# A change to a kernel

A Trainium2 kernel in raw Bass. Each change is traced through the code before it is run; then its result is given, and at the end why.

## The inputs

From the reference program:

~~~python
kernel_name = 'mk_metaformer_d4_conv_nchw256_r4_1cf09a'
~~~

The reference program's inputs, by name, type and shape:

~~~text
x: float32 [16, 64, 16, 16]
L0_conv_conv_up_w: float32 [32, 64, 3, 3]
L0_conv_conv_up_b: float32 [32]
L0_conv_centroids: float32 [32, 64]
L0_conv_upfc_w: float32 [64, 2048]
L0_conv_upfc_b: float32 [64]
L0_conv_t1_w: float32 [64, 128, 1, 1]
L0_conv_t1_b: float32 [64]
L0_conv_t2_w: float32 [64, 64, 1, 1]
L0_conv_t2_b: float32 [64]
L0_ffn_attention_mask: float32 [8, 1, 1, 1024]
L0_ffn_wr: float32 [64, 1]
L0_ffn_br: float32 [1]
L0_ffn_w1: float32 [64, 256]
L0_ffn_b1: float32 [256]
L0_ffn_w2: float32 [256, 64]
L0_ffn_b2: float32 [64]
L1_conv_w1: float32 [32, 64]
L1_conv_w2: float32 [64, 32]
L1_conv_w_enc: float32 [1, 64]
L1_conv_b_enc: float32 [1]
L1_ffn_gate_w: float32 [64, 16]
L1_ffn_gate_b: float32 [16]
L1_ffn_w1: float32 [16, 64, 128]
L1_ffn_w2: float32 [16, 64, 128]
L1_ffn_w3: float32 [16, 128, 64]
L2_conv_wq: float32 [128, 64]
L2_conv_wdw: float32 [64, 1, 3, 3]
L2_conv_wpw: float32 [256, 64]
L2_conv_wout: float32 [64, 128]
L2_conv_bout: float32 [64]
L2_ffn_Wr: float32 [64, 8]
L2_ffn_br: float32 [8]
L2_ffn_ln_g: float32 [8, 64]
L2_ffn_ln_b: float32 [8, 64]
L2_ffn_W1: float32 [8, 64, 256]
L2_ffn_b1: float32 [8, 256]
L2_ffn_W2: float32 [8, 256, 64]
L2_ffn_b2: float32 [8, 64]
L3_conv_w: float32 [64, 64, 3, 3]
L3_ffn_Wr: float32 [64, 8]
L3_ffn_br: float32 [8]
L3_ffn_W1: float32 [8, 64, 128]
L3_ffn_b1: float32 [8, 128]
L3_ffn_W2: float32 [8, 128, 64]
L3_ffn_b2: float32 [8, 64]
L3_ffn_gamma: float32 [64]
L3_ffn_beta: float32 [64]
~~~

## The kernel

This version passes the check below. Parts that the changes do not touch are left out, as marked.

~~~python
from contextlib import ExitStack, contextmanager
import concourse.bass as bass
from concourse import mybir
F32 = mybir.dt.float32
F32R = mybir.dt.float32r
I32 = mybir.dt.int32
ALU = mybir.AluOpType
ACT = mybir.ActivationFunctionType
X_AXIS = mybir.AxisListType.X
P = 128
B, C, H, W = 16, 64, 16, 16
PIX = H * W
TOK = B * PIX
NT = TOK // P
G = 4
TG = NT // G
BG = B // G
QG = BG // 2
CHUNK = 512
NCHUNK = TOK // CHUNK
PADW = W + 2
# ... lines 22 to 26 left out
E2, H2 = 8, 256
E3, H3 = 8, 128
HEADS, DH = 8, 16
INNER = HEADS * DH
def build(nc, a, out):
    ctx = ExitStack()
    with ctx:
# ... lines 34 to 45 left out
        def sb(name, shape, dt=F32, region="all"):
            size = 4
            for d in shape[1:]:
                size *= d
            at = BASE[region] + used[region]
            used[region] += (size + 31) // 32 * 32
            assert used[region] <= SIZE[region], (name, region, used[region])
            place[name] = at
            return nc.alloc_sbuf_tensor_at(name, shape, dt, offset=at)
# ... lines 55 to 64 left out
        def signals(*counts):
            made = {}
            for total, names in counts:
                for name in names.split():
                    handle, base = free.pop(0) if free else (sem(name), 0)
                    made[name] = Signal(handle, base)
                    made[name].total = total
                    made[name].lead = 0
            return made
        def retire(made):
            free.extend((x.sem, x.base + x.total) for name, x in made.items() if name[0] != "x")
        ps = ctx.enter_context(nc.psum_tensor("ps", [P, 8, 512], F32))
        ident = sb("ident", [P, P])
        ones = sb("ones", [P, P])
        neghalf = sb("neghalf", [P, NT])
        eps_c = sb("eps_c", [P, 4])
        band = sb("band", [P, 4])
        X = sb("X", [P, NT, C])
        XIN = sb("XIN", [P, B // 2, PIX])
        U = sb("U", [P, NT, C])
        Y = XIN[:, :, :].rearrange("p q s -> p (q s)").rearrange("p (t c) -> p t c", c=C)
        tok_tmp = [sb(f"tok_tmp{i}", [P, TG, C]) for i in range(2)]
        tok_split = [sb(f"tok_split{i}", [P, TG, 2, C], F32R) for i in range(2)]
        tokT = sb("tokT", [P, TOK], F32R)
        ST = sb("ST", [P, NT, 6])
        mean2x = sb("mean2x", [P, NT])
# ... lines 91 to 93 left out
        var = sb("var", [P, NT])
        vpe = sb("vpe", [P, NT])
        rstd = sb("rstd", [P, NT])
        nmean = sb("nmean", [P, NT])
        nmr = sb("nmr", [P, NT])
        n2 = sb("n2", [P, NT])
        n2b = sb("n2b", [P, NT])
        n2c = sb("n2c", [P, NT])
        rn = sb("rn", [P, NT])
# ... lines 103 to 178 left out
        r8 = [sb(f"r8{i}", [P, NT], region="mid") for i in range(8)]
# ... lines 180 to 192 left out
        wq_raw = sb("wq_raw", [INNER, C])
        wq_t = sb("wq_t", [P, INNER], region="mid")
        wq = sb("wq", [P, 2, INNER], F32R)
        wkv_raw = sb("wkv_raw", [INNER, 2, C])
        wkv = sb("wkv", [P, 2, INNER], region="mid")
        wo_raw = sb("wo_raw", [C, INNER])
        wo = sb("wo", [INNER, C], region="mid")
        b_o = sb("b_o", [P, C])
# ... lines 201 to 207 left out
        q_exp_buf = sb("q_exp_buf", [P, TG, INNER], region="late")
        qr = [sb(f"qr{i}", [P, TG * HEADS], region="late") for i in range(3)]
        q_T = sb("q_T", [INNER, TOK], region="late")
        kv_in = [sb(f"kv_in{i}", [P, CHUNK], region="late") for i in range(2)]
        k_exp = hid_buf[0:2]
        k_tok = [sb(f"k_tok{i}", [P, 4, INNER], region="late") for i in range(2)]
        v_tok = [sb(f"v_tok{i}", [P, 4, INNER], region="late") for i in range(2)]
        nkm = sb("nkm", [P, B], region="mid")
        ksum = sb("ksum", [P, B], region="mid")
        rks = sb("rks", [P, B], region="mid")
        CTX = sb("CTX", [INNER, B, INNER], region="late")
# ... lines 219 to 225 stand in the diff
        lnb = sb("lnb", [C, E2])
        b1_raw = sb("b1_raw", [2 * E2, P])
        b1_6 = sb("b1_6", [P, 2 * E2])
        b1_t = sb("b1_t", [P, 2 * E2])
        b2_6 = sb("b2_6", [P, E2 // 2])
        w1_raw = sb("w1_raw", [P, E2, H2], region="mid")
# ... lines 232 to 243 left out
        conv_copy = [sb(f"conv_copy{i}", [P, CHUNK], region="last") for i in range(2)]
# ... lines 245 to 255 left out
        im = [sb(f"im{i}", [B, E3], region="last") for i in range(8)]
        i1 = [sb(f"i1_{i}", [B, 1], region="last") for i in range(4)]
# ... lines 258 to 269 left out
        w1_pick = [sb(f"w1_pick{i}", [P, 2, H3], F32R, region="last") for i in range(8)]
        w2_pick = [sb(f"w2_pick{i}", [P, C], region="last") for i in range(8)]
        gelu_buf = [hid_buf[i // 2][:, (i % 2) * PIX:(i % 2 + 1) * PIX] for i in range(8)]
        sum_copy = [sb(f"sum_copy{i}", [P, PIX], region="last") for i in range(2)]
# ... lines 274 to 294 left out
        vlink, plink = vchain.link, pchain.link
        def bc(ap, n):
            return ap.unsqueeze(2).to_broadcast([ap.shape[0], ap.shape[1], n])
        def bcm(ap, n):
            return ap.unsqueeze(1).to_broadcast([ap.shape[0], n, ap.shape[1]])
# ... lines 300 to 307 left out
        def wwait(eng, key):
            eng.wait_ge(w_loaded[key][0], w_loaded[key][1])
# ... lines 310 to 337 left out
        s_cu, s_t, s_fc = [[sem(f"w_{part}_{step}") for step in ("ps", "copied", "split")] for part in ("cu", "t", "fc")]
# ... lines 339 to 367 left out
        def w0_scalar(act):
            act.wait_ge(s_cu[0], 1)
            src = ps[0:C, 0, 0:9 * K0].rearrange("p (t k) -> p t k", k=K0)
# ... lines 371 to 378 left out
            act.activation(centT[:, :], ps[0:C, 1, 3 * C:3 * C + K0], ACT.Copy).then_inc(s_t[1], 1)
        def fc_scalar(act):
            act.wait_ge(s_fc[0], 1)
            act.activation(fcT[:, :, :].rearrange("p j c -> p (j c)"), ps[:, 2:4, :].rearrange("p a b -> p (a b)"),
                           ACT.Copy).then_inc(s_fc[1], 1)
# ... lines 384 to 395 left out
        def ln_stats(dve, g, src, ready):
            t0, t1_ = g * TG, (g + 1) * TG
            for t in range(TG):
                last = dve.bn_stats(ST[:, t0 + t, :], src[:, t, :])
            vlink(last)
            st = ST[:, t0:t1_, :]
            dve.tensor_tensor(mean2x[:, t0:t1_], st[:, :, 1], st[:, :, 4], ALU.add)
            dve.tensor_tensor(mean_diff[:, t0:t1_], st[:, :, 1], st[:, :, 4], ALU.subtract)
            vlink(dve.tensor_tensor(m2_sum[:, t0:t1_], st[:, :, 2], st[:, :, 5], ALU.add))
            vlink(dve.scalar_tensor_tensor(m2_between[:, t0:t1_], mean_diff[:, t0:t1_], 0.25, mean_diff[:, t0:t1_], ALU.mult, ALU.mult))
            dve.scalar_tensor_tensor(var[:, t0:t1_], m2_sum[:, t0:t1_], 1.0 / C, m2_between[:, t0:t1_], ALU.mult,
                                     ALU.add).then_inc(ready.sem, 1)
        def ln_stats_of(dve, g, x_sem, var_sem, per=1):
            dve.wait_ge(*x_sem(per * (g + 1)))
            ln_stats(dve, g, X[:, g * TG:(g + 1) * TG, :], var_sem)
            dve.wait_ge(*var_sem(g + 1))
        def ln_rstd(pool, g, eps, ready, done):
            t0, t1_ = g * TG, (g + 1) * TG
            pool.wait_ge(*ready(g + 1))
            pool.tensor_tensor(nmean[:, t0:t1_], mean2x[:, t0:t1_], neghalf[:, t0:t1_], ALU.mult)
# ... lines 416 to 421 stand in the diff
                tt = g * TG + t
                last = act.activation(U[:, tt, :] if dst is None else dst[:, t, :], src[:, tt, :], ACT.Identity,
                                      bias=nmr[:, tt:tt + 1], scale=rstd[:, tt:tt + 1])
            last.then_inc(u_sem.sem, 1)
        STEPS = 6
        STEPS_AT = {9: (0,), 10: (1,), 11: (2, 3, 4), 13: (5,)}
        def chunk_stats(dve, i, src, ready, step):
# ... lines 429 to 438 left out
            else:
                vlink(dve.scalar_tensor_tensor(m2_between[:, sl], mean_diff[:, sl], 0.25, mean_diff[:, sl], ALU.mult, ALU.mult))
                dve.scalar_tensor_tensor(var[:, sl], m2_sum[:, sl], 1.0 / C, m2_between[:, sl], ALU.mult, ALU.add).then_inc(ready.sem, 1)
        def chunk_rstd(pool, i, eps, ready, done):
            sl = slice(4 * i, 4 * i + 4)
            pool.wait_ge(*ready(i + 1))
# ... lines 445 to 447 left out
            pool.tensor_tensor(nmr[:, sl], nmean[:, sl], rstd[:, sl], ALU.mult).then_inc(done.sem, 1)
        def chunk_norm(act, i, rstd_sem, u_sem, src=X, dst=U):
            act.wait_ge(*rstd_sem(i + 1))
# ... lines 451 to 453 left out
            last.then_inc(u_sem.sem, 1)
        def chunk_splits(dve, u_sem, fs_sem, ps_sem, groups):
            for g in groups:
                dve.wait_ge(*u_sem(2 * g + 2))
                if g >= 2:
                    dve.wait_ge(*ps_sem(2 * (g - 1)))
                split(dve, tok_split[g % 2], U[:, g * TG:(g + 1) * TG, :], fs_sem)
        def ln_norm_vector(dve, g, rstd_sem, u_sem, src=X, dst=None, by_dve=TG // 2):
            if by_dve:
                dve.wait_ge(*rstd_sem(g + 1))
            for t in range(by_dve):
                tt = g * TG + t
                last = dve.tensor_scalar(U[:, tt, :] if dst is None else dst[:, t, :], src[:, tt, :], rstd[:, tt:tt + 1],
                                         nmr[:, tt:tt + 1], ALU.mult, ALU.add)
            if by_dve:
                vlink(last)
            dve.wait_ge(*u_sem(g + 1))
        def ln_center(dve, g, src, dst):
            return dve.scalar_tensor_tensor(dst, bc(mean2x[:, g * TG:(g + 1) * TG], C), -0.5, src, ALU.mult, ALU.add)
        def split(dve, us, u, ready):
            vlink(dve.tensor_copy(us[:, :, 0, :], u))
            dve.tensor_tensor(us[:, :, 1, :], u, us[:, :, 0, :].bitcast(F32), ALU.subtract).then_inc(ready.sem, 1)
# ... lines 476 to 481 left out
        def to_padded(act, bank, xp, qi, done, extra_wait=None):
            v = ps[:, bank, :].rearrange("p (h r y x) -> p h r y x", h=2, r=2, x=W)
            for half in range(2):
                dst = xp[:, 2 * qi:2 * qi + 2, :].rearrange("p r (y x) -> p r y x", x=PADW)
# ... lines 486 to 501 left out
        def c0_vector(dve):
            dve.memset(b_cu[K0:C, :], 0.0).then_inc(s["consts"], 1)
            dve.wait_ge(s["consts"], NCONST)
            def stats(g):
                dve.wait_ge(s["xt_done"], g + 1)
                src = X[:, g * TG:(g + 1) * TG, :]
                ln_stats(dve, g, src, m["c0_var"])
            def norm(g):
                sl = slice(g * TG, (g + 1) * TG)
                src = X[:, sl, :]
# ... lines 512 to 631 left out
        def u_vector(dve):
            e0, e1, e2 = [x[:, :, :] for x in clus]
# ... lines 634 to 738 left out
        def t_vector(dve):
            wwait(dve, "b_t2")
            def hs(j):
# ... lines 742 to 744 left out
            def fin(g):
# ... lines 746 to 749 left out
                dve.tensor_tensor(mlp_out[g % 2][:, :, :], ps[:, 4 + g % 2, :].rearrange("p (t c) -> p t c", c=C),
                                  bcm(b_t2[:, :], TG), ALU.add).then_inc(m["t_o"].sem, 1)
# ... lines 752 to 775 left out
        def ln_pool(pool, eps, var_sem, rstd_sem):
            for g in range(G):
                ln_rstd(pool, g, eps, var_sem, rstd_sem)
        def ln_vector(dve, rstd_sem, u_sem, fs_sem, ps_sem, extra=None, by_dve=TG // 2):
            for g in range(G):
                sl = slice(g * TG, (g + 1) * TG)
                ln_norm_vector(dve, g, rstd_sem, u_sem, by_dve=by_dve)
                if g >= 2:
                    dve.wait_ge(*ps_sem(2 * (g - 1)))
# ... lines 785 to 791 stand in the diff
                    pe.wait_ge(*ft_sem(2 * g))
                else:
# ... lines 794 to 808 stand in the diff
                if g == 0:
                    for sem_, v in first_wait:
                        act.wait_ge(*sem_(v))
                for j in (2 * g, 2 * g + 1):
                    act.wait_ge(*ps_sem(j + 1))
                    if sums is None:
                        act.activation(tokT[:, j * CHUNK:(j + 1) * CHUNK], ps[:, j % 2, :], ACT.Copy).then_inc(ft_sem.sem, 1)
                        continue
                    for r in range(2):
                        src, dst = [x.rearrange("p (h r s) -> p r h s", h=2, r=2)[:, r, :, :]
                                    for x in (ps[:, j % 2, :], tokT[:, j * CHUNK:(j + 1) * CHUNK])]
                        last = act.activation(dst, src, ACT.Copy, accum_out=sums[:, 2 * j + r:2 * j + r + 1])
                    last.then_inc(ft_sem.sem, 1)
        def f_pool(pool):
            ln_pool(pool, 1e-5, m["f_var"], m["f_rstd"])
            for g in range(G):
                sl = slice(g * TG, (g + 1) * TG)
                pool.wait_ge(*m["f_fs"](g + 1))
                pool.tensor_tensor(X[:, sl, :], X[:, sl, :], U[:, sl, :], ALU.add).then_inc(m["f_u"].sem, 1)
        YB = (6, 5, 6, 5)
# ... lines 829 to 864 left out
        def f_scalar(act):
# ... lines 866 to 868 left out
            def gelu(j):
                for hc in range(2):
# ... lines 871 to 873 left out
                    act.activation(ffn_hid[j % 4][:, hc, :], ps[:, HID0[j % 2] + hc, :], ACT.Gelu_apprx_tanh,
                                   bias=b_f1[:, hc:hc + 1]).then_inc(m["f_h"].sem, 1)
# ... lines 876 to 890 left out
        def f_tensor(pe):
# ... lines 892 to 923 left out
                last.then_inc(m["f_y_ps"].sem, 1)
            def back(g):
# ... lines 926 to 928 left out
                for t in range(4):
                    dst = ps[:, YB[g], :].rearrange("p (j t c) -> p t j c", j=2, c=C)[:, t, :, :]
# ... lines 931 to 1006 left out
                dve.tensor_tensor(X[:, sl, :], X[:, sl, :], xc, ALU.add).then_inc(m["x3"].sem, 1)
                ln_stats_of(dve, g, m["x3"], e1["var"])
        def v_scalar(act):
# ... lines 1010 to 1013 left out
            act.activation(ba[0][:, :, :].rearrange("p b k -> p (b k)"), ps[0:C, 1, 0:C], ACT.Sigmoid,
                           bias=b_enc[:, :]).then_inc(m["v_a"].sem, 1)
            act.wait_ge(*m["v_s_ps"](1))
            act.activation(sg[:, :], ps[0:C, 3, 0:B], ACT.Sigmoid).then_inc(m["v_s"].sem, 1)
# ... lines 1018 to 1052 left out
        def router_tensor(pe, g, w2, ne, bank, done):
            for t in range(g * TG, (g + 1) * TG):
                at = t * 2 * ne
                last = pe.matmul(ps[:, bank + at // 512, at % 512:at % 512 + 2 * ne], tokT[:, t * P:(t + 1) * P],
                                 w2[:, :, :].rearrange("p h e -> p (h e)"), start=True, stop=True)
            last.then_inc(done.sem, 1)
# ... lines 1059 to 1063 left out
            last.then_inc(mm["dt_ps"].sem, 1)
        def router_logits(dve, mm, rts, half, ne, bias, bank, rescale=None):
# ... lines 1066 to 1075 left out
            dve.tensor_tensor(rt[1], rt[0], bc(r[0], ne), ALU.subtract).then_inc(mm["sub"].sem, 1)
# ... lines 1077 to 1106 left out
                dve.tensor_tensor(rt[5], rt[4], rt[7], ALU.add).then_inc(mm["top"].sem, 1)
# ... lines 1108 to 1110 left out
            act.activation(rts[half][2], rts[half][1], ACT.Exp).then_inc(mm["exp"].sem, 1)
# ... lines 1112 to 1123 left out
        def router_load(sp, mm, ne, i, landed):
            pairs = ne // 4
            dram = disp_dram[0 if ne == E1 else 1]
            for k in range(2):
                if i >= 1:
                    sp.wait_ge(*mm["w"](2 + (i - 1) * 2 * pairs + (k + 1) * pairs))
                for r in range(2):
                    src = dram[i, r * 2 * pairs + k * pairs:r * 2 * pairs + (k + 1) * pairs, :]
                    sp.dma_start(disp_all[r * C:(r + 1) * C, k, 0:pairs, :],
                                 src.unsqueeze(0).to_broadcast([C, pairs, CHUNK])).then_inc(landed[k], 16)
# ... lines 1134 to 1157 left out
        EXPERT1 = [t // 2 + PAIRS1 * (t % 2) for t in range(E1)]
        e1 = signals((G, "var rstd fs xu"), (2, "dt_ps dt sub exp top"), (G, "lg_ps"), (NCHUNK, "ft_ps ft x"), (N1, "h_ps h2_ps"),
                     (2 + N1, "act m1"), (4 + NCHUNK * PAIRS1, "o_ps"), (2 + NCHUNK * PAIRS1, "w"),
# ... lines 1161 to 1167 stand in the diff
        def e1_sync(sp):
            for h in range(2):
# ... lines 1170 to 1175 left out
        def e1_weights_vector(dve):
            dve.wait_ge(s["consts"], NCONST)
            wwait(dve, "gw")
            vlink(dve.tensor_copy(gw2[:, 0, :], gw[:, :]))
            dve.tensor_tensor(gw2[:, 1, :], gw[:, :], gw2[:, 0, :].bitcast(F32), ALU.subtract).then_inc(s_gw, 1)
        def e1_weights_scalar(act, step):
            k, i = step // 4, step % 4
            if step == 0:
                wwait(act, "w12")
            act.activation(w12[:, 0, k, 4 * i:4 * i + 4, :], w12_raw[:, k, 4 * i:4 * i + 4, :], ACT.Copy).then_inc(s_w12h, 1)
# ... lines 1186 to 1192 left out
        def e1_pool(pool):
            ln_pool(pool, 1e-5, e1["var"], e1["rstd"])
            hmask_pool(pool)
            def between(i, p):
                if i == 0 or (i == 1 and p == 1):
                    e = (PAIRS1 - 1) * i + p - 1
                    pool.wait_ge(*prep["hi"](e + 1))
                    pool.tensor_tensor(w1_6[:, 1, e, :], w1_whole[:, 1, e, :], w1_6[:, 0, e, :].bitcast(F32),
                                       ALU.subtract).then_inc(prep["lo"].sem, 1)
# ... lines 1202 to 1209 left out
        def experts_add(dve, mm, i):
            dve.wait_ge(*mm["ta"](i + 2))
            xs = X[:, bass.ts(i, 4), :]
            dve.tensor_tensor(xs, xs, out_sum[:, :, :], ALU.add).then_inc(mm["x"].sem, 1)
        def experts_finish(dve, mm, i):
# ... lines 1215 to 1258 stand in the diff
                vlink(dve.tensor_tensor(dw_lo[:, :], dw_raw[:, :], dw_hi[:, :].bitcast(F32), ALU.subtract))
                dve.tensor_tensor(wq[:, 1, :], wq_t[:, :], wq[:, 0, :].bitcast(F32), ALU.subtract)
                dve.tensor_tensor(gw2_6[:, 1, :], gw_6[:, :], gw2_6[:, 0, :].bitcast(F32), ALU.subtract)
# ... lines 1262 to 1264 left out
                last.then_inc(prep["att"].sem, 1)
        def prep_scalar(act, e):
            f = e // 2
            if e == 0:
                act.wait_ge(*prep["ln"](1))
                wwait(act, "e2w1")
            if e % 2 == 0:
                act.activation(w1_whole[:, 1, f, :], w1_raw[:, f, :], ACT.Copy, scale=lng[:, f:f + 1])
            else:
                act.activation(w1_6[:, 0, f, :], w1_raw[:, f, :], ACT.Copy, scale=lng[:, f:f + 1]).then_inc(prep["hi"].sem, 1)
        def e1_vector(dve):
# ... lines 1276 to 1321 left out
            chunk_splits(dve, m["d_u"], m["d_fs"], m["d_ft_ps"], (0, 1))
            experts_finish(dve, mm, NCHUNK - 1)
            for step in range(STEPS):
# ... lines 1325 to 1331 stand in the diff
            def chunk(i, prev, second=False):
                for e in range(E1):
# ... lines 1334 to 1349 left out
        def e1_tensor(pe):
# ... lines 1351 to 1353 left out
            pe.wait_ge(*m["x3"](G))
            ln_tensor(pe, mm["fs"], mm["ft_ps"], mm["ft"], then=lambda g: router_tensor(pe, g, gw2, E1, 6, mm["lg_ps"]))
            def hidden(i, e):
                for k in range(2):
                    pe.wait_ge(*mm[("act", "m1")[k]](i * E1 + (e + 1)))
                    for part in range(2):
                        last = pe.matmul(ps[:, 2 * k + e % 2, :], w12[:, part, k, EXPERT1[e], :], tokT[:, bass.ts(i, CHUNK)],
# ... lines 1361 to 1373 stand in the diff
                    pe.wait_ge(*mm["w"](i * PAIRS1 + (p + 1)))
                    for f in range(2):
# ... lines 1376 to 1399 left out
            for i in range(1, NCHUNK):
                chunk(i, i - 1)
# ... lines 1402 to 1408 stand in the diff
        def d_sync(sp):
            wdma(sp, "datt", wq_raw[:, :], a["L2_conv_wq"])
            wdma(sp, "datt", wkv_raw[:, :, :], a["L2_conv_wpw"].rearrange("(k p) c -> p k c", p=INNER))
            wdma(sp, "datt", wo_raw[:, :], a["L2_conv_wout"])
            for h in range(2):
                wdma(sp, "datt", dw_raw[h * C:(h + 1) * C, :], a["L2_conv_wdw"].rearrange("c i h w -> c (i h w)"))
            wdma(sp, "datt", b_o[:, :], a["L2_conv_bout"].unsqueeze(0).to_broadcast([P, C]))
        def hmask_pool(pool):
            pool.memset(hmask[:, :], 1.0).then_inc(m["d_hm"].sem, 1)
            hv = hmask[:, :].rearrange("p (h e) -> p h e", e=DH)
            pool.wait_ge(*m["d_hm"](1))
            pool.affine_select(out=hv, in_=hv, compare_op=ALU.is_ge, fill=0.0, base=0, pattern=[[-DH, HEADS], [0, DH]],
                               channel_multiplier=1).then_inc(m["d_hm"].sem, 1)
            pool.wait_ge(*m["d_hm"](2))
            pool.affine_select(out=hv, in_=hv, compare_op=ALU.is_ge, fill=0.0, base=DH - 1, pattern=[[DH, HEADS], [0, DH]],
                               channel_multiplier=-1).then_inc(m["d_hm"].sem, 1)
        ROUND = 1.5 * 2 ** 23
        def quantise(dve, step):
            if step == 0:
                wwait(dve, "cw")
# ... lines 1429 to 1455 left out
                vlink(dve.tensor_scalar(cw_q1, cw_q[:, :], 7.0, -7.0, ALU.min, ALU.max))
                vlink(dve.tensor_scalar(cw_q[:, :], cw_q1, amax[3][:, :], None, ALU.mult))
# ... lines 1458 to 1467 stand in the diff
                for j in range(2):
                    dve.wait_ge(*m["d_ql_ps"](2 * g + j + 1))
# ... lines 1470 to 1472 left out
                for j in range(2):
                    dve.tensor_tensor(q_logit[:, 4 * j:4 * j + 4, :].rearrange("p t (h d) -> p (t h) d", d=DH),
                                      ps[:, 2 + j, :].rearrange("p (t d) -> p t d", d=DH),
                                      bc(qr[0][:, j * 32:(j + 1) * 32], DH), ALU.subtract).then_inc(m["d_ql"].sem, 1)
            def q_norm(g):
                dve.wait_ge(*m["d_qe"](g + 1))
# ... lines 1479 to 1482 left out
                dve.tensor_tensor(qe, qe, bc(qr[1][:, :], DH), ALU.mult).then_inc(m["d_qn"].sem, 1)
# ... lines 1484 to 1496 left out
            for j in range(NCHUNK):
# ... lines 1498 to 1501 left out
                if j < 2:
                    chunk_splits(dve, m["d_u"], m["d_fs"], m["d_ft_ps"], (2 + j,))
# ... lines 1504 to 1507 left out
                quantise(dve, j)
            ctx_out(NCHUNK - 1)
# ... lines 1510 to 1523 stand in the diff
                    act.wait_ge(*m["d_cv_ps"](2 * (g - 1)))
                for j in range(2):
                    act.wait_ge(*m["d_ft_ps"](2 * g + j + 1))
                    act.activation(tokT[:, (2 * g + j) * CHUNK:(2 * g + j + 1) * CHUNK], ps[:, j, :], ACT.Copy)
                    to_padded(act, j, padded_img[g % 2], j, m["d_xp"])
            def q_exp(g):
# ... lines 1530 to 1532 left out
                act.activation(q_exp_buf[:, :, :].rearrange("p t c -> p (t c)"), q_logit[:, :, :].rearrange("p t c -> p (t c)"),
                               ACT.Exp).then_inc(m["d_qe"].sem, 1)
            def q_move(g):
                for j in range(2):
                    act.wait_ge(*m["d_qt_ps"](2 * g + j + 1))
                    act.activation(q_T[:, (2 * g + j) * CHUNK:(2 * g + j + 1) * CHUNK], ps[:, j, :], ACT.Copy).then_inc(m["d_qt"].sem, 1)
            def kd(j):
# ... lines 1540 to 1542 left out
                act.activation(kv_in[j % 2][:, :], ps[:, 4, :], ACT.Copy).then_inc(m["d_kd"].sem, 1)
            def kexp(j):
# ... lines 1545 to 1547 left out
                act.activation(v_tok[j % 2][:, :, :].rearrange("p t c -> p (t c)"), ps[:, 6, :], ACT.Copy).then_inc(m["d_v"].sem, 1)
                act.wait_ge(*m["d_km"](j + 1))
                for r in range(2):
                    b = 2 * j + r
                    last = act.activation(k_exp[j % 2][:, r * PIX:(r + 1) * PIX], ps[:, 5, r * PIX:(r + 1) * PIX], ACT.Exp,
                                          bias=nkm[:, b:b + 1], accum_out=ksum[:, b:b + 1])
                last.then_inc(m["d_ke"].sem, 1)
            def kt(j):
                act.wait_ge(*m["d_kt_ps"](j + 1))
                act.activation(k_tok[j % 2][:, :, :].rearrange("p t c -> p (t c)"), ps[:, 7, :], ACT.Copy).then_inc(m["d_kt"].sem, 1)
# ... lines 1558 to 1571 left out
            wwait(act, "datt")
            for j in range(NCHUNK):
                act.wait_ge(*m["d_o_ps"](j + 1))
# ... lines 1575 to 1583 stand in the diff
            def tr(g):
                pe.wait_ge(*m["d_fs"](g + 1))
                if g >= 1:
                    pe.wait_ge(*m["d_xp"](2 * g))
                transpose_tiles(pe, tok_split[g % 2], (0, 1), m["d_ft_ps"])
# ... lines 1589 to 1609 left out
            def kv(j):
                pe.wait_ge(*m["d_kd"](j + 1))
                if j >= 1:
                    pe.wait_ge(*m["d_ke"](j))
                    pe.wait_ge(*m["d_v"](j))
                pe.matmul(ps[:, 5, :], wkv[:, 0, :], kv_in[j % 2][:, :], start=True, stop=True).then_inc(m["d_k_ps"].sem, 1)
# ... lines 1616 to 1634 left out
            def qtr(g):
                pe.wait_ge(*m["d_qn"](g + 1))
# ... lines 1637 to 1659 left out
            def att(j):
# ... lines 1661 to 1664 left out
                for r in range(2):
                    b = 2 * j + r
                    image = lambda cols: cols.rearrange("p (h r s) -> p r h s", h=2, r=2)[:, r, :, :]
                    last = pe.matmul(image(ps[:, 2 + j % 2, :]), CTX[:, b, :], image(q_T[:, j * CHUNK:(j + 1) * CHUNK]),
                                     start=True, stop=True)
                last.then_inc(m["d_o_ps"].sem, 1)
            def proj(j):
# ... lines 1672 to 1678 stand in the diff
                last.then_inc(m["d_y_ps"].sem, 1)
            att(0)
            for j in range(NCHUNK):
                if j + 1 < NCHUNK:
                    att(j + 1)
                proj(j)
        retire(e1)
# ... lines 1686 to 1692 stand in the diff
        def e2_sync(sp):
            for h in range(2):
                wdma(sp, "e2s", gw_6[h * C:(h + 1) * C, :], a["L2_ffn_Wr"])
                wdma(sp, "e2s", lng_raw[:, h * C:(h + 1) * C], a["L2_ffn_ln_g"])
            wdma(sp, "e2s", b_gw_6[:, :], a["L2_ffn_br"].unsqueeze(0).to_broadcast([P, E2]))
            wdma(sp, "e2s", lnb_raw[:, :], a["L2_ffn_ln_b"])
            wdma(sp, "e2s", b1_raw[:, :], a["L2_ffn_b1"].rearrange("e (h p) -> (e h) p", p=P))
            sp.wait_ge(*m["x3"](1))
            for r in range(2):
                wdma(sp, "e2b", b2_6[r * C:(r + 1) * C, :], a["L2_ffn_b2"][r * PAIRS2:(r + 1) * PAIRS2, :].rearrange("p c -> c p"))
            for h in range(2):
                wdma(sp, "e2w1", w1_raw[h * C:(h + 1) * C, :, :], a["L2_ffn_W1"].rearrange("e d h -> d e h"))
# ... lines 1705 to 1709 left out
                    router_store(sp, e1, E1, range(4, 8), 1, s_stored[0])
                router_load(sp, e1, E1, i, s_landed[0])
# ... lines 1712 to 1722 stand in the diff
                    pool.tensor_tensor(w1_8[:, :, 1, :], w1_8raw[:, :, :], w1_8[:, :, 0, :].bitcast(F32), ALU.subtract).then_inc(m["q_i8lo"].sem, 1)
                if i >= 1 and p == 1:
                    chunk_rstd(pool, i - 1, eps_c, m["q_var"], m["q_rstd"])
            add_weighed(pool, e2, PAIRS2, between)
            chunk_rstd(pool, NCHUNK - 1, eps_c, m["q_var"], m["q_rstd"])
        def taps_tensor(pe, u):
            wv = cw_q[:, :].rearrange("o (c t) -> o t c", t=9)
            if u == 1:
                pe.wait_ge(*m["d_cw"](1))
# ... lines 1732 to 1739 left out
        def taps_vector(dve, u):
# ... lines 1741 to 1751 left out
            if u == 12:
                vlink(dve.tensor_copy(cw[:, :, 0, :], cw_t[:, :, :]))
            if u == 13:
# ... lines 1755 to 1773 stand in the diff
            wwait(dve, "e2b")
            def weigh(i, p):
# ... lines 1776 to 1778 left out
            def chunk(i, prev):
                for p in range(PAIRS2):
# ... lines 1781 to 1789 left out
                    if p == 1:
                        experts_finish(dve, mm, prev)
                        for step in range(STEPS):
                            chunk_stats(dve, prev, X, m["q_var"], step)
# ... lines 1794 to 1798 left out
            experts_finish(dve, mm, NCHUNK - 1)
            for step in range(STEPS):
# ... lines 1801 to 1815 stand in the diff
            def chunk(i, prev):
                for u in range(U2):
# ... lines 1818 to 1820 left out
                    act.activation(hid_buf[u % 8][:, :], ps[:, u % 4, :], ACT.Gelu, bias=b1_6[:, unit:unit + 1]).then_inc(mm["act"].sem, 1)
                    if u == 7 and prev is None:
                        router_move(act, mm, 0, 6)
                    if u == 12 and prev is None:
                        wwait(act, "i8")
                        act.activation(w1_8[:, :, 0, :], w1_8raw[:, :, :], ACT.Copy).then_inc(m["q_i8hi"].sem, 1)
# ... lines 1827 to 1829 left out
            with act.Fori(1, NCHUNK) as i:
                chunk(i, i - 1)
# ... lines 1832 to 1838 stand in the diff
                for part in range(2):
                    last = pe.matmul(ps[:, u % 4, :], w1_6[:, part, e, h * P:(h + 1) * P], tokT[:, bass.ts(i, CHUNK)],
                                     start=(part == 0), stop=(part == 1))
                last.then_inc(mm["h_ps"].sem, 1)
            pe.wait_ge(*prep["lo"](E2))
# ... lines 1844 to 1854 left out
            def chunk(i, prev):
                for p in range(PAIRS2):
                    for u in range(4 * p, 4 * p + 4):
                        hidden(i, u)
                    if p == 1 and prev is None:
                        router_transpose(pe, mm, route2, 0, (6,))
                        wwait(pe, "e2w2")
# ... lines 1862 to 2079 left out
        def i_scalar(act):
# ... lines 2081 to 2090 left out
            def gelu(two, p):
                for n in range(4):
# ... lines 2093 to 2095 left out
                    act.activation(gelu_buf[u], ps[:, HB[n], 0:PIX], ACT.Gelu,
                                   bias=b1u[:, n % 2, bass.ds(two * 4 + (2 * p + n // 2), 1)]).then_inc(m["i_h"].sem, 1)
            def move(two, p):
                act.wait_ge(*m["i_y_ps"](two * 8 + (4 * p + 12)))
                act.wait_ge(*m["i_t_ps"](two * 2 + (p + 1)))
                act.activation(sum_copy[p][:, :], ps[:, SUM[p], 0:PIX], ACT.Identity,
                               bias=b2u[:, bass.ds(two * 2 + p, 1)]).then_inc(m["i_yc"].sem, 1)
# ... lines 2103 to 2279 left out
~~~

## The check

Each version is built for the chip and then run in the instruction-level simulator with its race detector on. The run must end, and the outputs must be finite and agree with the reference within bounds. A version can fail by a data race, a semaphore race, a deadlock, NaN or inf, wrong values, a read of memory that it has not written, or a refusal by the build. The simulator fills memory that was never written with NaN and refuses most reads of bytes that still belong to an earlier tile. The race detector takes semaphore waits and drains, with what follows from them, as order. Queue order serves between TensorE's matmuls and transposes, except in the row-tile case below; on another engine it does not order a compute instruction's write after an earlier compute instruction's read, whatever the distance. It also counts as data races, when nothing orders them, two engines on one PSUM bank and 32-partition quadrant, reads included; two matmuls from different row tiles of one tiling mode into one bank and quadrant; and two Pool instructions in which different Q7 cores both read or both write the same 16 partitions, the cores being counted from each operand's start partition. A wait on an engine's compute instruction covers its earlier compute instructions. Most reads of SBUF or PSUM bytes last written under another tensor's name are refused, padding included.

## Change 1, to the kernel above

~~~diff
--- before.py
+++ after.py
@@ -219,7 +219,6 @@
         gw_6 = sb("gw_6", [P, E2])
         gw2_6 = sb("gw2_6", [P, 2, E2], F32R)
         b_gw_6 = sb("b_gw_6", [P, E2])
-        gsum = sb("gsum", [P, E2])
         lng_raw = sb("lng_raw", [E2, P])
         lnb_raw = sb("lnb_raw", [E2, C])
         lng = sb("lng", [P, E2])
@@ -416,6 +415,17 @@
             plink(pool.tensor_scalar(vpe[:, t0:t1_], var[:, t0:t1_], eps, None, ALU.add))
             plink(pool.tensor_tensor(rstd[:, t0:t1_], vpe[:, t0:t1_], neghalf[:, t0:t1_], ALU.pow))
             pool.tensor_tensor(nmr[:, t0:t1_], nmean[:, t0:t1_], rstd[:, t0:t1_], ALU.mult).then_inc(done.sem, 1)
+        def ln_twice_rstd(pool, g, eps, ready, done):
+            t0, t1_ = g * TG, (g + 1) * TG
+            pool.wait_ge(*ready(g + 1))
+            pool.tensor_tensor(nmean[:, t0:t1_], mean2x[:, t0:t1_], neghalf[:, t0:t1_], ALU.mult)
+            plink(pool.tensor_scalar(vpe[:, t0:t1_], var[:, t0:t1_], 1.0 + eps, eps * eps, ALU.mult, ALU.add))
+            plink(pool.tensor_tensor(rstd[:, t0:t1_], vpe[:, t0:t1_], neghalf[:, t0:t1_], ALU.pow))
+            pool.tensor_tensor(nmr[:, t0:t1_], nmean[:, t0:t1_], rstd[:, t0:t1_], ALU.mult).then_inc(done.sem, 1)
+        def ln_once_rstd(pool, g, eps, done):
+            sl = slice(g * TG, (g + 1) * TG)
+            plink(pool.tensor_scalar(n2[:, sl], var[:, sl], eps, None, ALU.add))
+            pool.tensor_tensor(rn[:, sl], n2[:, sl], neghalf[:, sl], ALU.pow).then_inc(done.sem, 1)
         def ln_norm(act, g, rstd_sem, u_sem, src=X, dst=None, by_dve=TG // 2):
             act.wait_ge(*rstd_sem(g + 1))
             for t in range(by_dve, TG):
@@ -785,7 +795,7 @@
                 split(dve, tok_split[g % 2], U[:, sl, :], fs_sem)
                 if extra:
                     extra(g, sl)
-        def ln_tensor(pe, fs_sem, ps_sem, ft_sem, first_wait=(), then=None):
+        def ln_tensor(pe, fs_sem, ps_sem, ft_sem, first_wait=(), then=None, fill=None):
             for g in range(G):
                 pe.wait_ge(*fs_sem(g + 1))
                 if g >= 1:
@@ -794,15 +804,15 @@
                     for sem_, v in first_wait:
                         pe.wait_ge(*sem_(v))
                 transpose_tiles(pe, tok_split[g % 2], (0, 1), ps_sem)
+                if fill:
+                    fill(pe, g)
                 if g >= 1 and then:
                     then(g - 1)
             if then:
                 pe.wait_ge(*ft_sem(2 * G))
                 then(G - 1)
-        def ln_scalar(act, rstd_sem, u_sem, ps_sem, ft_sem, first_wait=(), sums=None, by_dve=TG // 2, then=None):
+        def ln_scalar(act, rstd_sem, u_sem, ps_sem, ft_sem, first_wait=(), sums=None, by_dve=TG // 2):
             ln_norm(act, 0, rstd_sem, u_sem, by_dve=by_dve)
-            if then:
-                then(act)
             for g in range(G):
                 if g + 1 < G:
                     ln_norm(act, g + 1, rstd_sem, u_sem, by_dve=by_dve)
@@ -1161,7 +1171,7 @@
                      (1 + NCHUNK * (PAIRS1 - 1), "acc"), (1 + NCHUNK, "t_ps ta"))
         e1["o_ps"].lead = 4
         s_stored, s_landed = [sem(f"disp_stored{k}") for k in range(2)], [[sem(f"disp_landed{k}{h}") for h in range(2)] for k in range(2)]
-        prep = signals((1, "filled ln bias_ps bias att"), (E2, "hi lo"))
+        prep = signals((1, "filled ln moved bias_ps bias att"), (E2, "hi lo"))
         s_w12 = sem("w12_split")
         s_w12h = sem("w12_hi")
         s_gw = sem("gw_split")
@@ -1215,44 +1225,48 @@
             experts_sum(dve, mm, i)
             experts_add(dve, mm, i)
             dve.wait_ge(*mm["x"](i + 1))
-        AT_WO, AT_GSUM = 3 * INNER, 3 * INNER + C
-        AT_B1, AT_LNG = AT_GSUM + E2, AT_GSUM + 3 * E2
-        AT_LNB, AT_BIAS = AT_LNG + E2, AT_LNG + 2 * E2
+        AT_WO, AT_B1 = 3 * INNER, 3 * INNER + C
+        AT_LNG = AT_B1 + 2 * E2
+        AT_LNB = AT_LNG + E2
         def prep_tensor(pe):
-            pe.wait_ge(*m["x3"](1))
+            pe.wait_ge(*m["v_s"](1))
             wwait(pe, "datt")
             wwait(pe, "e2s")
-            pe.transpose(ps[:, 4, AT_LNG:AT_LNG + E2], lng_raw[:, :], ident[0:E2, 0:E2])
-            pe.transpose(ps[0:C, 4, AT_LNB:AT_LNB + E2], lnb_raw[:, :], ident[0:E2, 0:E2])
-            pe.transpose(ps[0:C, 4, 0:INNER], wq_raw[:, :], ident[:, :])
+            pe.transpose(ps[:, 3, AT_LNG:AT_LNG + E2], lng_raw[:, :], ident[0:E2, 0:E2])
+            pe.transpose(ps[0:C, 3, AT_LNB:AT_LNB + E2], lnb_raw[:, :], ident[0:E2, 0:E2])
+            pe.transpose(ps[0:C, 3, 0:INNER], wq_raw[:, :], ident[:, :])
             for k in range(2):
-                pe.transpose(ps[0:C, 4, (1 + k) * INNER:(2 + k) * INNER], wkv_raw[:, k, :], ident[:, :])
-            pe.transpose(ps[:, 4, AT_WO:AT_WO + C], wo_raw[:, :], ident[0:C, 0:C])
-            pe.matmul(ps[:, 4, AT_GSUM:AT_GSUM + E2], ones[0:C, :], gw_6[0:C, :], start=True, stop=True)
-            pe.transpose(ps[:, 4, AT_B1:AT_B1 + 2 * E2], b1_raw[:, :], ident[0:2 * E2, 0:2 * E2]).then_inc(prep["filled"].sem, 1)
-            pe.wait_ge(*prep["ln"](1))
-            wwait(pe, "e2w1")
-            for u in range(2 * E2):
-                last = pe.matmul(ps[:, 4, AT_BIAS + u:AT_BIAS + u + 1], w1_raw[0:C, u // 2, (u % 2) * P:(u % 2 + 1) * P],
+                pe.transpose(ps[0:C, 3, (1 + k) * INNER:(2 + k) * INNER], wkv_raw[:, k, :], ident[:, :])
+            pe.transpose(ps[:, 3, AT_WO:AT_WO + C], wo_raw[:, :], ident[0:C, 0:C])
+            pe.transpose(ps[:, 3, AT_B1:AT_B1 + 2 * E2], b1_raw[:, :], ident[0:2 * E2, 0:2 * E2]).then_inc(prep["filled"].sem, 1)
+        def bias_tensor(pe, g):
+            if g >= 2:
+                return
+            if g == 0:
+                pe.wait_ge(*prep["ln"](1))
+                wwait(pe, "e2w1")
+                pe.wait_ge(*m["d_v"](NCHUNK))
+            for u in range(g * E2, (g + 1) * E2):
+                last = pe.matmul(ps[:, 6, u:u + 1], w1_raw[0:C, u // 2, (u % 2) * P:(u % 2 + 1) * P],
                                  lnb[:, u // 2:u // 2 + 1], start=True, stop=True)
-            last.then_inc(prep["bias_ps"].sem, 1)
+            if g == 1:
+                last.then_inc(prep["bias_ps"].sem, 1)
         def prep_ln(act):
             act.wait_ge(*prep["filled"](1))
-            act.activation(lng[:, :], ps[:, 4, AT_LNG:AT_LNG + E2], ACT.Copy)
-            act.activation(lnb[:, :], ps[0:C, 4, AT_LNB:AT_LNB + E2], ACT.Copy).then_inc(prep["ln"].sem, 1)
+            act.activation(lng[:, :], ps[:, 3, AT_LNG:AT_LNG + E2], ACT.Copy)
+            act.activation(lnb[:, :], ps[0:C, 3, AT_LNB:AT_LNB + E2], ACT.Copy).then_inc(prep["ln"].sem, 1)
         def prep_vector(dve, g):
             if g == 1:
-                dve.wait_ge(*prep["bias_ps"](1))
+                dve.wait_ge(*prep["filled"](1))
                 for h in range(2):
                     hs = slice(h * C, (h + 1) * C)
-                    dve.tensor_copy(wq_t[hs, :], ps[0:C, 4, 0:INNER])
+                    dve.tensor_copy(wq_t[hs, :], ps[0:C, 3, 0:INNER])
                     dve.tensor_copy(ident2[hs, :], ident[hs, hs])
-                    dve.tensor_copy(wkv[hs, :, :].rearrange("p k i -> p (k i)"), ps[0:C, 4, INNER:3 * INNER])
-                dve.tensor_copy(gsum[:, :], ps[:, 4, AT_GSUM:AT_GSUM + E2])
+                    dve.tensor_copy(wkv[hs, :, :].rearrange("p k i -> p (k i)"), ps[0:C, 3, INNER:3 * INNER])
                 dve.tensor_copy(dw_hi[:, :], dw_raw[:, :])
-                vlink(dve.tensor_copy(b1_t[:, :], ps[:, 4, AT_B1:AT_B1 + 2 * E2]))
-                dve.tensor_copy(wo[:, :], ps[:, 4, AT_WO:AT_WO + C])
-                dve.tensor_tensor(b1_6[:, :], b1_t[:, :], ps[:, 4, AT_BIAS:AT_BIAS + 2 * E2], ALU.add).then_inc(prep["bias"].sem, 1)
+                dve.tensor_copy(b1_t[:, :], ps[:, 3, AT_B1:AT_B1 + 2 * E2])
+                dve.tensor_copy(wo[:, :], ps[:, 3, AT_WO:AT_WO + C]).then_inc(prep["moved"].sem, 1)
+                dve.wait_ge(*prep["moved"](1))
                 dve.tensor_copy(wq[:, 0, :], wq_t[:, :])
                 vlink(dve.tensor_copy(gw2_6[:, 0, :], gw_6[:, :]))
             if g == 2:
@@ -1325,7 +1339,8 @@
                 chunk_stats(dve, NCHUNK - 1, X, m["d_var"], step)
         def e1_scalar(act):
             mm = e1
-            ln_scalar(act, mm["rstd"], mm["xu"], mm["ft_ps"], mm["ft"], by_dve=0, then=prep_ln)
+            prep_ln(act)
+            ln_scalar(act, mm["rstd"], mm["xu"], mm["ft_ps"], mm["ft"], by_dve=0)
             act.sem_inc(mm["act"].sem, 2)
             router_scalar(act, mm, route1, 0)
             router_scalar(act, mm, route1, 1)
@@ -1361,13 +1376,13 @@
                                          start=(part == 0), stop=(part == 1))
                     last.then_inc(mm[("h_ps", "h2_ps")[k]].sem, 1)
             pe.wait_ge(s_w12, 8)
+            pe.wait_ge(*prep["moved"](1))
             hidden(0, 0)
             hidden(0, 1)
             pe.sem_inc(mm["o_ps"].sem, 4)
             pe.sem_inc(mm["t_ps"].sem, 1)
             router_transpose(pe, mm, route1, 0, (5, 6))
             wwait(pe, "w3")
-            pe.wait_ge(*prep["bias"](1))
             def outp(i, q):
                 pe.wait_ge(*mm["m1"](i * E1 + (4 * q + 6)))
                 for p in (2 * q, 2 * q + 1):
@@ -1402,7 +1417,7 @@
             outp(NCHUNK - 1, E1 // 4 - 1)
             back(NCHUNK - 1)
         retire(sig3)
-        sig5 = signals((G, "d_fs d_qe d_qn d_y x5"), (3, "d_hm"), (1, "d_cw"),
+        sig5 = signals((G, "d_fs d_qe d_qn d_xo x5"), (3, "d_hm"), (1, "d_cw"),
                        (NCHUNK, "d_var d_rstd d_u d_ft_ps d_xp d_ql_ps d_ql d_qt_ps d_qt d_cv_ps d_kd d_k_ps d_km d_ke d_v_ps d_v d_kt_ps d_kt"),
                        (NCHUNK, "d_c_ps d_c d_o_ps d_g d_y_ps"))
         m.update(sig5)
@@ -1458,10 +1473,6 @@
             if step == 7:
                 vlink(dve.tensor_tensor(cw_q1, cw_q[:, :], cw_raw, ALU.subtract))
                 dve.tensor_tensor(cw_q[:, :], cw_raw, cw_q1, ALU.add).then_inc(m["d_cw"].sem, 1)
-        def second_stats(dve, g):
-            ln_norm_vector(dve, g, e2["rstd"], e2["xu"])
-            ln_stats(dve, g, U[:, g * TG:(g + 1) * TG, :], e2["var2"])
-            dve.wait_ge(*e2["var2"](g + 1))
         def d_vector(dve):
             dve.wait_ge(*m["d_hm"](3))
             def q_center(g):
@@ -1510,14 +1521,18 @@
             for g in range(G):
                 sl = slice(g * TG, (g + 1) * TG)
                 dve.wait_ge(*m["d_y_ps"](2 * g + 2))
-                dve.tensor_tensor(tok_tmp[g % 2][:, :, :], ps[:, 4 + g % 2, :].rearrange("p (t c) -> p t c", c=C), bcm(b_o[:, :], TG),
-                                  ALU.add).then_inc(m["d_y"].sem, 1)
-                dve.wait_ge(*m["d_y"](g + 1))
-                dve.tensor_tensor(X[:, sl, :], X[:, sl, :], tok_tmp[g % 2][:, :, :], ALU.add).then_inc(m["x5"].sem, 1)
+                dve.wait_ge(*m["d_xo"](g + 1))
+                dve.tensor_tensor(X[:, sl, :], X[:, sl, :], ps[:, 4 + g % 2, :].rearrange("p (t c) -> p t c", c=C),
+                                  ALU.add).then_inc(m["x5"].sem, 1)
                 ln_stats_of(dve, g, m["x5"], e2["var"])
                 if g >= 1:
-                    second_stats(dve, g - 1)
-            second_stats(dve, G - 1)
+                    e2_front(dve, g - 1)
+            e2_front(dve, G - 1)
+        def e2_front(dve, g):
+            ln_norm_vector(dve, g, e2["rstd"], e2["xu"])
+            if g >= 2:
+                dve.wait_ge(*e2["ft_ps"](2 * (g - 1)))
+            split(dve, tok_split[g % 2], U[:, g * TG:(g + 1) * TG, :], e2["fs"])
         def d_scalar(act):
             def padded(g):
                 if g >= 2:
@@ -1575,9 +1590,8 @@
                 if j >= 2:
                     act.wait_ge(*m["d_y_ps"](j - 1))
                 act.activation(k_exp[j % 2][:, :], ps[:, 2 + j % 2, :], ACT.Gelu).then_inc(m["d_g"].sem, 1)
-                if j % 2 == 1 and j >= 3:
-                    ln_norm(act, j // 2 - 1, e2["rstd"], e2["xu"])
-            ln_norm(act, G - 1, e2["rstd"], e2["xu"])
+                if j % 2 == 1 and j >= 5:
+                    ln_norm(act, j // 2 - 2, e2["rstd"], e2["xu"])
         def d_tensor(pe):
             pe.wait_ge(*e1["ta"](NCHUNK + 1))
             pe.wait_ge(*prep["att"](1))
@@ -1672,7 +1686,7 @@
                 g = j // 2
                 pe.wait_ge(*m["d_g"](j + 1))
                 if g >= 2 and j % 2 == 0:
-                    pe.wait_ge(*m["d_y"](g - 1))
+                    pe.wait_ge(*m["x5"](g - 1))
                 for t in range(4):
                     o = (j % 2) * 4 + t
                     last = pe.matmul(ps[:, 4 + g % 2, o * C:(o + 1) * C], k_exp[j % 2][:, t * P:(t + 1) * P], wo[:, :], start=True, stop=True)
@@ -1686,7 +1700,7 @@
         U2 = 2 * E2
         PAIRS2 = E2 // 2
         EXPERT2 = [t // 4 + PAIRS2 * (t % 4 // 2) for t in range(U2)]
-        e2 = signals((G, "var rstd xu var2 rstd2 xu2 fs"), (G, "lg_ps"), (1, "sub exp top dt_ps dt"), (NCHUNK, "ft_ps ft x"),
+        e2 = signals((G, "var rstd xu once fs"), (G, "lg_ps"), (1, "sub exp top dt_ps dt"), (NCHUNK, "ft_ps ft x"),
                      (4 + NCHUNK * U2, "act"), (NCHUNK * U2, "h_ps"), (2 + NCHUNK * PAIRS2, "o_ps w"),
                      (1 + NCHUNK * (PAIRS2 - 1), "acc"), (1 + NCHUNK, "t_ps ta"))
         e2["o_ps"].lead = 2
@@ -1712,11 +1726,18 @@
             sp.wait_ge(*e1["x"](NCHUNK))
             wdma(sp, "e2w2", w2_6[:, :, :, :], a["L2_ffn_W2"].rearrange("e (h p) o -> p e h o", p=P))
         def e2_pool(pool):
-            ln_rstd(pool, 0, 1e-5, e2["var"], e2["rstd"])
-            for g in range(G):
-                if g + 1 < G:
-                    ln_rstd(pool, g + 1, 1e-5, e2["var"], e2["rstd"])
-                ln_rstd(pool, g, 1e-5, e2["var2"], e2["rstd2"])
+            wwait(pool, "datt")
+            for g in range(G):
+                sl = slice(g * TG, (g + 1) * TG)
+                pool.wait_ge(*m["d_u"](2 * g + 2))
+                pool.tensor_tensor(X[:, sl, :], X[:, sl, :], bcm(b_o[:, :], TG), ALU.add).then_inc(m["d_xo"].sem, 1)
+            for g in (0, 1):
+                ln_twice_rstd(pool, g, 1e-5, e2["var"], e2["rstd"])
+            ln_once_rstd(pool, 0, 1e-5, e2["once"])
+            for g in (2, 3):
+                ln_twice_rstd(pool, g, 1e-5, e2["var"], e2["rstd"])
+            for g in (1, 2, 3):
+                ln_once_rstd(pool, g, 1e-5, e2["once"])
             def between(i, p):
                 if i == 0 and p == 1:
                     pool.wait_ge(*m["q_i8hi"](1))
@@ -1755,19 +1776,15 @@
                 dve.tensor_tensor(cw[:, :, 1, :], cw_t[:, :, :], cw[:, :, 0, :].bitcast(F32), ALU.subtract).then_inc(m["q_w"].sem, 1)
         def e2_vector(dve):
             mm = e2
-            for g in range(G):
-                ln_norm_vector(dve, g, mm["rstd2"], mm["xu2"], src=U, dst=tok_tmp[g % 2], by_dve=3)
-                if g >= 2:
-                    dve.wait_ge(*mm["ft_ps"](2 * (g - 1)))
-                split(dve, tok_split[g % 2], tok_tmp[g % 2][:, :, :], mm["fs"])
             dve.sem_inc(mm["w"].sem, 2)
             dve.sem_inc(mm["ta"].sem, 1)
             def rescale(dve, r1, r2):
-                dve.tensor_tensor(r8[6][:, :], vpe[:, :], rstd[:, :], ALU.mult)
-                vlink(dve.tensor_scalar(r8[7][:, :], mean2x[:, :], 0.5, None, ALU.mult))
-                dve.tensor_tensor(r2, bc(r8[7][:, :], E2), bcm(gsum[:, :], NT), ALU.mult)
-                vlink(dve.tensor_tensor(r1, r1, bc(r8[6][:, :], E2), ALU.mult))
-                vlink(dve.tensor_tensor(r1, r1, r2, ALU.add))
+                dve.wait_ge(*mm["once"](G))
+                vlink(dve.tensor_tensor(r8[6][:, :], vpe[:, :], rstd[:, :], ALU.mult))
+                vlink(dve.tensor_tensor(r8[7][:, :], r8[6][:, :], rn[:, :], ALU.mult))
+                vlink(dve.tensor_tensor(r1, r1, bc(r8[7][:, :], E2), ALU.mult))
+            dve.wait_ge(*prep["bias_ps"](1))
+            dve.tensor_tensor(b1_6[:, :], b1_t[:, :], ps[:, 6, 0:2 * E2], ALU.add).then_inc(prep["bias"].sem, 1)
             router_logits(dve, mm, route2, 0, E2, b_gw_6[:, :], 7, rescale)
             for step in range(TOP2_STEPS):
                 router_top2(dve, mm, route2, 0, E2, step)
@@ -1801,15 +1818,12 @@
                 chunk_stats(dve, NCHUNK - 1, X, m["q_var"], step)
         def e2_scalar(act):
             mm = e2
-            for g in range(G + 1):
-                if g < G:
-                    if g >= 2:
-                        act.wait_ge(*mm["fs"](g - 1))
-                    ln_norm(act, g, mm["rstd2"], mm["xu2"], src=U, dst=tok_tmp[g % 2], by_dve=3)
-                if g >= 1:
-                    for j in (2 * g - 2, 2 * g - 1):
-                        act.wait_ge(*mm["ft_ps"](j + 1))
-                        act.activation(tokT[:, j * CHUNK:(j + 1) * CHUNK], ps[:, j % 2, :], ACT.Copy).then_inc(mm["ft"].sem, 1)
+            for g in range(G):
+                for j in (2 * g, 2 * g + 1):
+                    act.wait_ge(*mm["ft_ps"](j + 1))
+                    act.activation(tokT[:, j * CHUNK:(j + 1) * CHUNK], ps[:, j % 2, :], ACT.Copy).then_inc(mm["ft"].sem, 1)
+                if g + 2 < G:
+                    ln_norm(act, g + 2, mm["rstd"], mm["xu"])
             act.wait_ge(*prep["bias"](1))
             act.sem_inc(mm["act"].sem, 4)
             router_scalar(act, mm, route2, 0)
@@ -1832,7 +1846,7 @@
             chunk_norm(act, NCHUNK - 1, m["q_rstd"], m["q_u"])
         def e2_tensor(pe):
             mm = e2
-            ln_tensor(pe, mm["fs"], mm["ft_ps"], mm["ft"], then=lambda g: router_tensor(pe, g, gw2_6, E2, 7, mm["lg_ps"]))
+            ln_tensor(pe, mm["fs"], mm["ft_ps"], mm["ft"], then=lambda g: router_tensor(pe, g, gw2_6, E2, 7, mm["lg_ps"]), fill=bias_tensor)
             def hidden(i, u):
                 e, h = EXPERT2[u], u % 2
                 pe.wait_ge(*mm["act"](i * U2 + (u + 1)))
~~~

### Trace

1. Hunks in order:
- `gsum` is dropped.
- `ln_twice_rstd` and `ln_once_rstd` are added on Pool (`n2`, `rn`).
- `ln_tensor` gains `fill`; `ln_scalar` loses `then`.
- `prep` gains `moved`.
- The prep transposes move from PSUM bank 4 to bank 3 behind `v_s`; the bias matmuls move to bank 6 in e2.
- `prep_ln` runs first in `e1_scalar`.
- PE waits `moved` before `hidden(0, 0)`; the `bias` wait before `outp` goes.
- `d_y` becomes `d_xo`; Pool adds `b_o` into X, and DVE adds PSUM straight into X.
- `second_stats` becomes `e2_front`, with norm and split inside the d tail.
- ACT norms of groups 0 and 1 stay in d; 2 and 3 go to `e2_scalar`.
- `proj` waits `x5`.
- The e2 signals lose `var2 rstd2 xu2` and gain `once`; `rescale` is rewritten; `b1_6` is formed in e2.

2. Arithmetic. The first norm scales by (v+e)^-1/2, and the variance of its result is v/(v+e). The product with the second scale is (v+e·(v+e))^-1/2 = (v(1+e)+e²)^-1/2, which is what `1.0 + eps, eps * eps` then pow gives. The router needs the once-normed logits. `vpe * rstd` is the inverse of the double scale, times `rn` = (v+e)^-1/2, so `r1` comes back to the once-normed value. The old `gsum` term corrected for a residual mean that is about zero. The values agree.

3. Bank 3 columns: AT_WO = 384, AT_B1 = 448, AT_LNG = 464, AT_LNB = 472, end 480, under 512. Every output lies in one bank.

4. Do ACT and DVE read bank 3 together? ACT `prep_ln` and DVE `prep_vector` both wait only `filled`, and the check counts reads of one bank and quadrant by two engines. The old DVE wait on `bias_ps` ordered them through PE's `ln` wait; that wait is gone. However, `extra(g, sl)` in `ln_vector` runs after `ln_norm_vector`, which ends with `dve.wait_ge(*u_sem(g + 1))`. For g=1 that is `xu`(2), incremented by ACT's `ln_norm` of group 1, issued after `prep_ln(act)`. A wait on an engine's compute instruction covers its earlier compute instructions, so the ACT reads precede the DVE reads. The call line of `prep_vector` is left out; its g argument fits `extra`. On that reading the pair is ordered.

5. Who next writes bank 3? `hidden` with k=1 and e odd writes 2*1+1 = 3. PE waits `moved`(1), placed on DVE's last bank-3 copy, and by step 4 this also covers ACT. The transposes in `ln_tensor` use banks 0 and 1, and the e1 router matmuls use 6 and 7. Bank 4 is no longer used by prep, so the `bias` wait removed before `outp` guarded nothing now present. Closed.

6. Bank 3 before prep: the last printed reader is the Sigmoid on `ps[0:C, 3, 0:B]`, which increments `v_s`; PE waits it. Other v-stage uses of bank 3 are in left-out lines.

7. Startup order: ACT now waits `filled` before anything else in e1. `filled` needs PE past v, `v_s`, and the DMAs `datt` and `e2s`; `e2s` is queued in `e2_sync` ahead of its `x3` wait. None needs ACT in e1. DVE's `moved` follows `xu`(2), and PE waits it only after `ln_tensor`. No cycle.

8. Data in `prep_vector`: `dw_raw` and `gw_6` come by DMA; `filled` follows PE's `wwait` on `datt` and `e2s`. `wq_t` is read after `dve.wait_ge(*prep["moved"](1))`. Closed.

9. X between Pool and the others: Pool waits `d_u(2 * g + 2)`, so for g=0 chunks 0 and 1 are normed, and for g=3 the count is 8. ACT's `d_u` follows `d_rstd`, `d_var` and the DVE expert add, so all earlier X accesses of those rows are done. `b_o` is covered by `wwait(pool, "datt")`. DVE's add waits `d_xo(g + 1)`; it has one PSUM operand and an SBUF output, allowed per the Trainium skill's PSUM page. Pool touches SBUF only.

10. Banks 4 and 5 in `proj`: g=2 waits `x5`(1), g=3 waits `x5`(2). Each is incremented by the DVE add that reads the bank two groups earlier. Correct slots.

11. Deadlock trial of the tail. DVE g=0 gives x5(1), var(1). DVE g=1 gives x5(2), var(2), then `e2_front(0)` needs `xu`(1). ACT gives it at j=5 after d_g(6), needing rstd(1) only. At j=7 ACT waits d_o_ps(8) and d_y_ps(6); PE issues att(7) before proj(6), and proj(5) needs d_g(6). ACT then norms group 1 on rstd(2).
DVE g=2 gives var(3), then front(1) takes xu(2). DVE g=3 gives var(4); front(2) needs xu(3), which ACT gives in `e2_scalar` after ft_ps(2), and PE reaches that with fs(1). front(3) needs xu(4), after ft_ps(4), from fs(2). Both fs values are already issued by then.
Pool runs twice 0, 1, once 0, twice 2, 3, then once 1..3; the once calls wait nothing new. No cycle.

12. `tok_split`: front(2) waits ft_ps(2) before overwriting slot 0, front(3) waits ft_ps(4) before slot 1. Fronts 0 and 1 follow d_y_ps, which covers PE's d transposes. DVE reads U after `vlink` and `xu`. Closed.

13. Pool chains: `nmean` is unlinked, but the `plink` on `vpe` covers it before `nmr`. `ln_once_rstd` reads `var` of groups whose `var` count Pool has already waited on. `n2` to `rn` is linked. DVE rescale waits `once`(4), covering `vpe`, `rstd` and `rn`; the q statistics overwrite `var` later on DVE.

14. Bank 6 in e2: PE waits `d_v`(8), covering ACT's last v copy. Columns 0..15 are filled at g=0 and g=1, then `bias_ps`. DVE reads after that wait. PE's later bank-6 transpose follows `hidden`, which waits `act`, whose 4 is added after ACT waits `bias`. `b1_t` was written before `moved`. Closed.

15. `w1_raw` now lives until e2. It is in region "mid", as is `r8`, which e2's router uses. Whether another tensor, such as `w2_6` loaded after `e1["x"]`, lies over it is in left-out lines; nothing printed shows it.

16. Semaphore reuse: `v_s` belongs to a set made before e1. The printed `retire(sig3)` comes after e1, so an early sig5 increment such as `d_hm` could share its handle; the allocation is left out. `prep` is not retired on the printed lines before the e2 signals. Counts match: `once` 4, `xu` 4, `fs` 4, `moved` 1.

17. Weighing: no printed line yields a certain fault. The riskiest new access is the shared read of bank 3 by ACT and DVE, closed by `dve.wait_ge(*u_sem(g + 1))` together with `prep_ln(act)` standing first in `e1_scalar`. The residue is the hidden overlays and handles of steps 6, 15 and 16. The forecast is a pass, with a race as the likeliest alternative.

Verdict before the run: it passes the check (chance of passing: 74 in 100).

### Result

The version passed the check.

## Why change 1 passed

A near version failed with a data race:

~~~text
RaceCondition: Single-core race (core 0)
READ(wq_t_200) without proper synchronization with prior op WRITE(wq_t_200) which is DVE instruction #415, but this READ is only synchronized with DVE instructions through #413.
Prior Instruction I-3262 : DVE TensorCopy wait:S[f_y_ps]>=5 out=[dt.float32@wq_t_200_set:[[128, 64], [1, 128]]] in=[dt.float32@ps_set+1536:[[4096, 64], [1, 128]]] 
Current Instruction I-3271 : DVE TensorCopy out=[dt.float32r@wq_201_set:[[256, 128], [1, 128]]] in=[dt.float32@wq_t_200_set:[[128, 128], [1, 128]]] 
~~~

From that version to this one:

~~~diff
--- before.py
+++ after.py
@@ -1267,4 +1267,5 @@
                 dve.tensor_copy(b1_t[:, :], ps[:, 3, AT_B1:AT_B1 + 2 * E2])
                 dve.tensor_copy(wo[:, :], ps[:, 3, AT_WO:AT_WO + C]).then_inc(prep["moved"].sem, 1)
+                dve.wait_ge(*prep["moved"](1))
                 dve.tensor_copy(wq[:, 0, :], wq_t[:, :])
                 vlink(dve.tensor_copy(gw2_6[:, 0, :], gw_6[:, :]))
~~~

The change drops an order inside `prep_vector`. The old code wrote `wq_t`, then ran `vlink(dve.tensor_copy(b1_t[:, :], ...))`, and only later read it in `dve.tensor_copy(wq[:, 0, :], wq_t[:, :])`; that link is the visible candidate for the old protection, though the helper's body is left out. The new `b1_t` copy has no link. `moved` is incremented on the last bank-3 copy, and `dve.wait_ge(*prep["moved"](1))` stands before the read. By the stated check, a wait on an engine's compute instruction covers its earlier compute instructions, so both `wq_t` halves are covered.

The near version lacks just this wait. Its message pairs I-3262, the 64-partition copy from `ps_set+1536` (bank 3, since 3 × 512 = 1536), with I-3271, the `wq` copy. The write is DVE instruction #415 and the read is synchronized only through #413. An increment without a wait orders nothing on DVE itself.

The rule comes from the message and the check. The Trainium skill's VectorE page likewise says its DRAIN does not make a same-engine read-after-write safe, but reports that one intervening DVE op removed the staleness measured. Other copies stand between this pair, so chip harm from the near version is unclear; not run.

The trace in hindsight. Step 8 decided it: "`wq_t` is read after `dve.wait_ge(*prep["moved"](1))`" names the very line that the near version lacks, though it does not ask what ordered the pair before. Step 17 instead ranks the ACT and DVE reads of bank 3 as riskiest; the near run does not speak of that pair.



Step 4 rested on the left-out call of `prep_vector`, and steps 7 and 5 lean on it; steps 6, 15 and 16 rested on left-out lines. The pass settles these doubts for the simulator only. On step 16, the message prints the first DVE copy's wait as `S[f_y_ps]>=5`, which fits `filled`(1) on a reused handle with base 4.

To carry over. When a block of same-engine copies is reordered and a link is dropped from it, find for each later read of a freshly copied tensor the wait that now covers the write; a semaphore increment alone orders nothing on that engine.
